# A change to a kernel

A Trainium2 kernel in raw Bass. Each change is traced through the code before it is run; then its result is given, and at the end why.

## The inputs

From the reference program:

~~~python
kernel_name = 'mk_flamingo_gated_d2_seqx_r8_5d1c3a'
~~~

The reference program's inputs, by name, type and shape:

~~~text
x: float32 [64, 64, 256]
ctx_2048: float32 [64, 64, 256]
g_xattn: float32 [2]
g_ffn: float32 [2]
L0_xattn_Wq: float32 [256, 256]
L0_xattn_bq: float32 [256]
L0_xattn_Wk: float32 [256, 256]
L0_xattn_bk: float32 [256]
L0_xattn_Wv: float32 [256, 256]
L0_xattn_bv: float32 [256]
L0_xattn_Wo: float32 [256, 256]
L0_xattn_bo: float32 [256]
L0_ffn_gate_w: float32 [16, 256]
L0_ffn_gate_b: float32 [16]
L0_ffn_w1: float32 [16, 176, 256]
L0_ffn_b1: float32 [16, 176]
L0_ffn_w2: float32 [16, 256, 176]
L0_ffn_b2: float32 [16, 256]
L0_ffn_w3: float32 [16, 176, 256]
L0_ffn_b3: float32 [16, 176]
L0_ffn_ws1: float32 [352, 256]
L0_ffn_bs1: float32 [352]
L0_ffn_ws2: float32 [256, 352]
L0_ffn_bs2: float32 [256]
L0_ffn_ws3: float32 [352, 256]
L0_ffn_bs3: float32 [352]
L1_xattn_w: float32 [256]
L1_xattn_u: float32 [256]
L1_ffn_gate_weight: float32 [64, 256]
L1_ffn_gate_up_weights: float32 [64, 256, 192]
L1_ffn_down_weights: float32 [64, 96, 256]
~~~

## The kernel

This version passes the check below. Parts that the changes do not touch are left out, as marked.

~~~python
from contextlib import ExitStack
import concourse.bass as bass
from concourse import mybir
F32 = mybir.dt.float32
BF16 = mybir.dt.bfloat16
I32 = mybir.dt.int32
U32 = mybir.dt.uint32
ALU = mybir.AluOpType
ACT = mybir.ActivationFunctionType
AX = mybir.AxisListType.X
P = 128
D = 256
# ... lines 13 to 24 left out
SEQ = 64
GB = GS // SEQ
# ... lines 27 to 32 left out
YB = 8
# ... lines 34 to 43 left out
VT = YB
# ... lines 45 to 53 left out
L0 = Layer("a", 16, 6, 176, 2, True)
L1 = Layer("b", 64, 8, 96, 1, False)
MT = max(L0.tiles, L1.tiles)
def flamingo(nc, x, ctxT, gates, wqkvT, bqkv, woT, bo, gate0T, gate0b, exp0, exp0b, sh1T, sh3T, sh2T, shb, bs2,
# ... lines 58 to 65 left out
    with ctx:
# ... lines 67 to 72 left out
        def sem(name):
            return ctx.enter_context(nc.semaphore(name))
# ... lines 75 to 82 left out
        before = sb("before", [P, P], BF16)
# ... lines 84 to 96 left out
        h_y = sb("h_y", [P, YB, D])
        e_xT = h_y[:].rearrange("p (s c a) d -> p s c (a d)", s=2, c=KC)
        ps = ctx.enter_context(nc.psum_tensor("ps", [P, 8, 512], F32))
# ... lines 100 to 188 left out
                s_("gap", [P, (g0_end - nc.sbuf_base) // 4])
            w_all0 = s_("w_all0", [P, L0.E * L0.W])
            assert nc.sbuf_base <= nc.sbuf_top - big, (nc.sbuf_base, nc.sbuf_top - big)
        with ExitStack() as st:
            s_ = sb_in(st)
            s_("h_x", [P, NB, HB, RW])
            s_("routing", [P, (g1_end - nc.sbuf_base) // 4])
            w_n1 = s_("w_n1", [P, GT, D])
            w_wu = s_("w_wu", [P, 2 * KC])
            w_dec = s_("w_dec", [P, KC, GB, SEQ + 1])
            w_k = s_("w_k", [P, KC, GB, SEQ + 1])
            w_v = s_("w_v", [P, 2, KC, GS])
            w_o = s_("w_o", [P, KC, GB, SEQ + 1])
            minus = s_("minus", [P, P])
            w_a2 = s_("w_a2", [P, KC, GB, SEQ + 1])
            w_e2 = s_("w_e2", [P, KC, GB, SEQ + 1])
            w_ex = s_("w_ex", [P, KC, 2, GB, SEQ])
            w_ev = s_("w_ev", [P, GB, SEQ + 1])
            w_max = s_("w_max", [P, KC, GB, SEQ])
            w_p = s_("w_p", [P, KC, GB, SEQ + 1])
            w_q = s_("w_q", [P, KC, GB, SEQ + 1])
            w_n = s_("w_n", [P, KC, GB, SEQ])
            w_d = s_("w_d", [P, KC, GB, SEQ])
            w_m = s_("w_m", [P, GB, SEQ])
            w_y = s_("w_y", [P, KC, GB, SEQ])
            w_end = nc.sbuf_base
            k_a = s_("k_a", [P, GT, L0.K * D])
            assert nc.sbuf_base <= nc.sbuf_top - big, (nc.sbuf_base, nc.sbuf_top - big)
        with ExitStack() as st:
            s_ = sb_in(st)
            s_("h_x", [P, NB, HB, RW])
            c_a = s_("c_a", [P, GT, CHOICES * D])
            c_x = s_("c_x", [P, GT, D])
            assert nc.sbuf_base <= nc.sbuf_top - big
# ... lines 223 to 229 stand in the diff
        const_ready = sem("const_ready")
        tanh_done = sem("tanh_done")
        var_ready = sem("var_ready")
        std_ready = sem("std_ready")
        xn_ready = sem("xn_ready")
        tr_done = sem("tr_done")
        xT_ready = sem("xT_ready")
        ctx_in = [sem(f"ctx_in{s}") for s in range(2)]
        kv_done = sem("kv_done")
        kv_out = sem("kv_out")
        kv_st = [sem(f"kv_st{s}") for s in range(2)]
        q_done = sem("q_done")
        q_out = sem("q_out")
        q_st = sem("q_st")
        pad_zero = sem("pad_zero")
        kq_in = [sem(f"kq_in{s}") for s in range(2)]
        v_in = sem("v_in")
        sc_done = sem("sc_done")
        sub_done = sem("sub_done")
        exp_done = sem("exp_done")
        pt_done = sem("pt_done")
        pt_ready = sem("pt_ready")
        pv_done = sem("pv_done")
        o_done = sem("o_done")
        ot_done = sem("ot_done")
        ot_ready = sem("ot_ready")
        o_st = [sem(f"o_st{s}") for s in range(2)]
        o_in = [sem(f"o_in{s}") for s in range(2)]
        op_done = sem("op_done")
        d_in = sem("d_in")
        bo_in = sem("bo_in")
        gate_in = sem("gate_in")
        shared_in = sem("shared_in")
        void0_st = [sem(f"void0_st{s}") for s in range(2)]
# ... lines 264 to 274 left out
        g_rank = sem("g_rank")
        g_slot = sem("g_slot")
        tiles_done = sem("tiles_done")
        tiles_sum = sem("tiles_sum")
        sh_done = sem("sh_done")
        sh_silu = sem("sh_silu")
        sh_h = sem("sh_h")
        sh_z = sem("sh_z")
        sh_zu = sem("sh_zu")
        lay = {}
        for L in (L0, L1):
            n = L.name
            lay[n] = dict(
                row_st=[sem(f"row_st{n}{s}") for s in range(RS)],
                x_in=[sem(f"x_in{n}{s}") for s in range(NB_OF[n])],
                ix_ready=sem(f"ix_ready{n}"),
                t_done=sem(f"t_done{n}"),
                t_ready=sem(f"t_ready{n}"),
                u_done=sem(f"u_done{n}"),
                b_done=sem(f"b_done{n}"),
                s_done=sem(f"s_done{n}"),
                h_done=sem(f"h_done{n}"),
                ht_done=sem(f"ht_done{n}"),
                ht_ready=sem(f"ht_ready{n}"),
                d_done=sem(f"d_done{n}"),
                y_done=sem(f"y_done{n}"),
                y_st=[sem(f"y_st{n}{s}") for s in range(YB)],
            )
        s_in = [sem(f"s_in{h}") for h in range(2)]
        sx_in = sem("sx_in")
        s_done = sem("s_done")
        c_in = [sem(f"c_in{j}") for j in range(GT)]
        c_done = sem("c_done")
        wk_y = sem("wk_y")
# ... lines 309 to 314 stand in the diff
        t_done = sem("t_done")
        wk_yt = sem("wk_yt")
        wk_yu = sem("wk_yu")
        wk_v = [sem(f"wk_v{s}") for s in range(2)]
        wk_vu = sem("wk_vu")
        wk_in = sem("wk_in")
        wk_var = sem("wk_var")
        wk_std = sem("wk_std")
        wk_xn = sem("wk_xn")
        wk_tr = sem("wk_tr")
        wk_k = sem("wk_k")
        k_in = sem("k_in")
        k_done = sem("k_done")
        w_in = sem("w_in")
        x_st = sem("x_st")
        out_st = sem("out_st")
        void_in = sem("void_in")
        void1_st = sem("void1_st")
        block = ctx.enter_context(nc.Block())
        stages = ["A", "B", "G0", "H0", "M", "H1", "I1"]
        turn_bank = {"a": 2, "b": 4}
        logit_bank = {"a": 2, "b": 7}
        rank_bank = {"a": 3, "b": 7}
        spread = (2, 3, 6)
        done = {"a": 0, "b": NG}
        def tiles_of_groups(L, n):
            return NTOK // NG * L.K // P * n + L.E - 1
        SUM_PARTS = {"a": 6, "b": 5}
        sum_at = {"a": {}, "b": {}}
        place_a = {}
        room = {}
        j = 0
        for t in range(NT - GT):
            late = t // GT == NG - 2
# ... lines 349 to 381 left out
        def results_landed(eng, L):
            for s in range(YB):
                eng.wait_ge(lay[L.name]["y_st"][s], 16 * (L.tiles // YB))
        @block.sync
        def _(sp):
            def load(dst, src):
                sp.dma_start(dst, src).then_inc(in_sem, 16)
# ... lines 389 to 499 left out
            def token_in(t):
                if t % GT == 0:
                    n = tiles_of_groups(L1, t // GT + 1)
                    for s in range(YB):
                        sp.wait_ge(lay["b"]["y_st"][s], 16 * ((n - s + YB - 1) // YB))
# ... lines 505 to 516 left out
            def slots(L):
# ... lines 518 to 521 left out
                if L is L1:
# ... lines 523 to 525 left out
                for m in range(max(n, max(load_at, default=0) + 1)):
# ... lines 527 to 531 left out
                    if L is L0 and nb <= m < nb + L1.tiles // VT:
# ... lines 533 to 586 left out
        def _(pool):
# ... lines 588 to 614 left out
            pool.drain().then_inc(diag_zero, 1)
            def default_copy(i):
                pool.dma_start(default_rows[i], default_tiles).then_inc(void_in, 16)
                pool.wait_ge(void_in, 16 * i + 32)
            for i in range(VOID_A):
                default_copy(i)
            end_stage(pool, "A")
            pool.wait_ge(tanh_done, 1)
            pool.wait_ge(bo_in, 16)
            pool.tensor_tensor(bo_row[:], bo_row[:], tgate[:, 0:1].to_broadcast([P, D]), ALU.mult)
            pool.drain()
            for t in range(0, NT, GT):
                pool.tensor_tensor(x_res[:, t:t + GT, :], x_res[:, t:t + GT, :],
                                   bo_row[:].unsqueeze(1).to_broadcast([P, GT, D]), ALU.add)
            for i in range(VOID_B):
                pool.wait_ge(sc_done, i + 1)
                default_copy(VOID_A + i)
            def numbers(L):
                count(r_l[L.name]["ie"][:], [[1, L.E]])
                pool.drain().then_inc(const_ready, 1)
            def dispatch(L):
                q = lay[L.name]
                for g in range(NG):
                    pool.wait_ge(g_slot, done[L.name] + g + 1)
                    if L is L0 and g >= 2:
                        voids_landed(pool, g)
                    for j in range(GT):
                        for k in range(L.K):
                            pool.indirect_dma_start(
                                xs_d[L.name], bass.IndirectOffsetOnAxis(ap=slot_of[:, g * GT + j, k:k + 1], axis=0),
                                h_x[:, g % NB, j, :], None).then_inc(q["row_st"][g % NB], 16)
            def experts(L):
                q = lay[L.name]
                def body(b):
# ... lines 649 to 655 stand in the diff
                for b in range(0, L.tiles // TD):
                    body(b)
            pool.wait_ge(sc_done, NG)
            numbers(L0)
            end_stage(pool, "B")
            dispatch(L0)
            experts(L0)
            wait_stage(pool, "H0")
            dispatch(L1)
            experts(L1)
            results_landed(pool, L1)
            wait_stage(pool, "I1")
        @block.tensor
        def _(pe):
            for L in (L0, L1):
                for name in ("t_done", "u_done", "ht_done", "d_done"):
                    pe.sem_inc(lay[L.name][name], 2)
            def transposes(g):
                pe.wait_ge(xn_ready, g + 1)
                if g:
                    pe.wait_ge(xT_ready, g)
                for j in range(GT):
                    for c in range(KC):
                        m = pe.transpose(ps[:, c, j * P:(j + 1) * P], n_x[:, g % 2, j, c * P:(c + 1) * P], ident[:])
                m.then_inc(tr_done, 1)
            def projection(j, src):
                for c in range(KC):
                    m = pe.matmul(ps[:, 2 + j, :], a_w[:, (j // KC) * KC + c, (j % KC) * P:(j % KC) * P + P],
                                  src[:, c, :], start=(c == 0), stop=(c == KC - 1))
                return m
            def keys_and_values(g):
                pe.wait_ge(ctx_in[g % 2], 16 * (g // 2) + 16)
                for j in range(2 * KC):
                    if g:
# ... lines 690 to 840 left out
                if g + 2 < NG:
                    turned(L0, g + 2)
                if g + 3 < NG:
                    projected(g + 3)
                if g + 2 < NG:
                    logits(L0, g + 2, e_g0)
                if g and g + 1 < NG:
                    ranks(L0, g + 1)
                shared_down(g)
            experts_of_tiles(L0, 1)
            end_stage(pe, "G0")
            def experts(L, w_all):
                q = lay[L.name]
                h1 = L.H // L.NC
                def tr(i, s, b):
                    nb = NB_OF[L.name]
                    if s % HB == 0:
                        pe.wait_ge(q["x_in"][i // HB % nb], 16 * (i // HB // nb) + 16)
                    for c in range(KC):
                        m = pe.transpose(ps[:, s % 2, c * P:(c + 1) * P],
                                         h_x[:, i // HB % nb, s % HB, c * P:(c + 1) * P], ident[:])
                    m.then_inc(q["t_done"], 1)
                def up(i, s, e):
                    pe.wait_ge(q["t_ready"], i + 3)
                    for c in range(KC):
                        m = pe.matmul(ps[:, 2 + s % 2, 0:2 * L.H], h_xT[:, s % 2, c, :],
                                      w_all[:, bass.ds(e * L.W + c * 2 * L.H, 2 * L.H)],
                                      start=(c == 0), stop=(c == KC - 1))
                    m.then_inc(q["u_done"], 1)
                def turn(i, s):
                    pe.wait_ge(q["h_done"], i + 3)
                    for j in range(L.NC):
                        m = pe.transpose(ps[0:h1, 4 + s % 2, j * P:(j + 1) * P],
                                         h_h[:, s % 2, j * h1:(j + 1) * h1], ident[:])
# ... lines 875 to 881 stand in the diff
                                      w_all[0:w, bass.ds(e * L.W + L.up0 + j * D, D)],
                                      start=(j == 0), stop=(j == L.NC - 1))
                    m.then_inc(q["d_done"], 1)
                last = [None] * 4
                def body(b, first):
                    known = list(last)
                    for s in range(TD):
                        j = TD * b + s
                        tr(j, s, b)
                        if not (first and s < 1):
                            up(j - 1, (s - 1) % TD, known[s + 3])
                        if s % 4 == 0:
                            known += four_experts(pe, L, TD // 4 * b + s // 4)
                        if not (first and s < 2):
                            turn(j - 2, (s - 2) % TD)
                        if not (first and s < 3):
                            down(j - 3, (s - 3) % TD, known[s + 1])
                    last[:] = known[TD:]
                pe.wait_ge(w_in, 16 * w_count[L.name])
                body(0, True)
                for b in range(1, L.tiles // TD):
                    body(b, False)
                n = L.tiles
                known = last
                up(n - 1, (n - 1) % TD, known[3])
                turn(n - 2, (n - 2) % TD)
                down(n - 3, (n - 3) % TD, known[1])
                turn(n - 1, (n - 1) % TD)
                down(n - 2, (n - 2) % TD, known[2])
                down(n - 1, (n - 1) % TD, known[3])
            experts(L0, w_all0)
            end_stage(pe, "H0")
            def last_choices_summed():
                pe.wait_ge(k_in, 16)
                pe.wait_ge(wk_yu, 2)
                for h in range(2):
                    for k in range(L0.K):
                        m = pe.matmul(ps[:, h, :], ident[:], k_a[:, 2 * h:2 * h + 2, k * D:(k + 1) * D],
                                      start=(k == 0), stop=(k == L0.K - 1))
                m.then_inc(k_done, 1)
            def differences(g, c):
                o_prev, o_now = w_o[:, c, :, 0:SEQ], w_o[:, c, :, 1:SEQ + 1]
                key, largest = w_k[:, c, :, 1:SEQ + 1], w_max[:, c]
# ... lines 925 to 931 stand in the diff
            def keys_turned(g):
                pe.wait_ge(wk_xn, g + 1)
                for j in range(GT):
                    for c in range(KC):
                        m = pe.transpose(ps[:, 4 + c, j * P:(j + 1) * P], w_n1[:, j, c * P:(c + 1) * P], ident[:])
                m.then_inc(wk_tr, 1)
            def states_back(g):
                pe.wait_ge(wk_y, g + 1)
                if g:
                    pe.wait_ge(wk_yu, g)
                for j in range(GT):
                    for c in range(KC):
                        m = pe.transpose(ps[:, j // 2, (j % 2) * D + c * P:(j % 2) * D + c * P + P],
                                         w_y[:, c].rearrange("p b t -> p (b t)")[:, j * P:(j + 1) * P], ident[:])
                m.then_inc(wk_yt, 1)
            keys_turned(0)
            pe.wait_ge(wk_in, 48)
            for g in range(NG + 1):
# ... lines 950 to 956 stand in the diff
                if g:
                    turned(L1, g - 1)
                    logits(L1, g - 1, e_g1)
                if g + 1 < NG:
                    keys_turned(g + 1)
                if g:
                    ranks(L1, g - 1)
            experts_of_tiles(L1, 2)
            end_stage(pe, "M")
            experts(L1, w_all1)
            end_stage(pe, "H1")
            end_stage(pe, "I1")
        @block.scalar
        def _(act):
            act.sem_inc(ot_ready, 1)
            for s in range(2):
                act.sem_inc(o_st[s], 16)
            for L in (L0, L1):
                act.sem_inc(lay[L.name]["t_ready"], 2)
                act.sem_inc(lay[L.name]["ht_ready"], 2)
            act.sem_inc(lay["a"]["y_done"], YB)
            kv_v = qkv_d.rearrange("u j (c p) n -> u p (j c) n", p=P)
            def keys_and_values_out(g):
                s = g % 2
                if g >= 2:
                    act.wait_ge(kv_st[s], 16 * (g // 2))
                for j in range(2 * KC):
                    act.wait_ge(kv_done, 2 * KC * g + j + 1)
                    act.activation(a_kv[:, s, j, :], ps[:, 2 + j, :], ACT.Identity, bias=a_b[:, j:j + 1])\
                       .then_inc(kv_out, 1)
                act.wait_ge(kv_out, 2 * KC * (g + 1))
                act.dma_start(kv_v[g, :, 0:2 * KC], a_kv[:, s]).then_inc(kv_st[s], 16)
            def queries_out(g):
                if g:
# ... lines 991 to 1063 left out
                act.wait_ge(sh_h, n + 1)
                act.activation(e_sg[0:w, n % 2, :], ps[0:w, 4 + 2 * (n % 2), :], ACT.Silu, bias=e_b[0:w, q:q + 1])\
                   .then_inc(sh_silu, 1)
            results_out(NG - 2, 0, NG // 2 - 1)
            deviations(L0, 0)
            turned(L0, 0)
            results_out(NG - 1, 1, NG // 2 - 1)
            exponentials_of(L0, 0)
            end_stage(act, "B")
            def voids_in(g):
                if g >= 4:
                    voids_landed(act, g - 2)
                for i in range(voids_of(g), voids_of(g + 1)):
                    act.dma_start(default_rows[i], default_tiles).then_inc(void0_st[g % 2], 16)
            voids_in(2)
            deviations(L0, 1)
            turned(L0, 1)
            exponentials_of(L0, 1)
            voids_in(3)
            deviations(L0, 2)
            for g in range(NG):
                if g + 4 < NG:
                    voids_in(g + 4)
                for q in range(3):
                    shared_gate(g, q)
                if g + 2 < NG:
                    turned(L0, g + 2)
                if g + 3 < NG:
                    deviations(L0, g + 3)
                if g + 2 < NG:
                    exponentials_of(L0, g + 2)
            end_stage(act, "G0")
            def experts(L):
                q = lay[L.name]
# ... lines 1098 to 1104 stand in the diff
                    if L.bias:
# ... lines 1106 to 1117 stand in the diff
                    if t % GT == 0:
                        n = tiles_of_groups(L0, t // GT + 1)
                        for s in range(YB):
                            act.wait_ge(lay["a"]["y_st"][s], 16 * ((n - s + YB - 1) // YB))
                    if t >= 2:
                        act.wait_ge(t_done, t - 1)
                    act.dma_start(h_c[:, t % 2], y_tok[t // GT, :, t % GT, 0:L0.K * D]).then_inc(t_in[t % 2], 16)
                y_tok = y_d["a"][0:NTOK * CHOICES].rearrange("(g j p k) d -> g p j (k d)", j=GT, p=P, k=CHOICES)
                first_tokens = {step: t for t, step in sum_at["a"].items()} if L is L0 else {}
                def result(i):
                    s = i % TD
                    if i >= YB:
                        act.wait_ge(q["y_st"][s % YB], 16 * (i // YB))
                    act.wait_ge(q["ix_ready"], i // HB + 1)
                    act.wait_ge(q["d_done"], i + 3)
                    act.activation(h_y[:, s % YB, :], ps[:, 6 + s % 2, 0:D], ACT.Copy,
                                   scale=h_sum[:, s // HB, s % HB, 0:1]).then_inc(q["y_done"], 1)
                def body(b, first):
                    for s in range(TD):
                        j = TD * b + s
                        tr(j, s)
                        if L is L0 and j >= 4:
                            result(j - 4)
                        if not (first and s < 1):
                            gate(j - 1, (s - 1) % TD)
                        if not (first and s < 2):
                            turn(j - 2, (s - 2) % TD)
                        if j in first_tokens:
                            token_in(first_tokens[j])
                act.preload_act_table(ACT.Silu)
                for b in range(L.tiles // TD):
# ... lines 1149 to 1161 stand in the diff
                act.wait_ge(wk_var, n)
                act.activation(rstd[:, part], mean_v[:, part], ACT.Sqrt).then_inc(wk_std, 1)
            def scaled(g, dst):
                for j in range(GT):
                    t = g * GT + j
                    m = act.activation(dst[:, j, 0:D], x_res[:, t, :], ACT.Identity, bias=mean[:, t:t + 1],
                                       scale=rstd[:, t:t + 1])
                return m
            def keys_normalised(g):
                act.wait_ge(wk_scale, 2 if g == NG - 1 else 1)
                if g:
                    act.wait_ge(wk_tr, g)
                scaled(g, w_n1).then_inc(wk_xn, 1)
            def rows_normalised(g):
                act.wait_ge(g_scale, g + 1)
                scaled(g, h_x[:, g % NB]).then_inc(g_norm, 1)
            def keys_turned(g):
                act.wait_ge(wk_tr, g + 1)
                for c in range(KC):
                    m = act.copy(w_k[:, c, :, 1:SEQ + 1], ps[:, 4 + c, :].rearrange("p (b t) -> p b t", t=SEQ))
                m.then_inc(wk_k, 1)
            def decays(g, c):
                outs = (w_a2[:, c, :, 1:SEQ + 1], w_e2[:, c, :, 1:SEQ + 1], w_ex[:, c, 0], w_ex[:, c, 1])
# ... lines 1185 to 1192 stand in the diff
                        act.activation(outs[v], src, ACT.Exp, bias=shifts[v]).then_inc(wk_exp, 1)
            key_deviations(1, slice(0, NT - GT))
            keys_normalised(0)
            keys_turned(0)
            act.wait_ge(wk_in, 48)
            for g in range(NG + 1):
                if g < NG:
                    decays(g, 0)
                    decays(g, 1)
                if g:
                    deviations(L1, g - 1)
                    rows_normalised(g - 1)
                    if g == 1:
                        results_landed(act, L0)
                    turned(L1, g - 1)
                    exponentials_of(L1, g - 1)
                if g == 3:
                    key_deviations(2, slice(NT - GT, NT))
                if g + 1 < NG:
                    keys_normalised(g + 1)
                    keys_turned(g + 1)
            end_stage(act, "M")
            experts(L1)
            end_stage(act, "H1")
            end_stage(act, "I1")
        @block.vector
        def _(dve):
            dve.sem_inc(sh_h, 2)
            dve.sem_inc(lay["b"]["y_done"], YB)
            for L in (L0, L1):
                dve.sem_inc(lay[L.name]["h_done"], 2)
            def group_stats(g):
                for j in range(GT):
                    t = g * GT + j
                    dve.bn_stats(stats[:, bass.ds(t, 1), :].rearrange("p a k -> p (a k)"),
                                 x_res[:, bass.ds(t, 1), :].rearrange("p a d -> p (a d)"))
            def moments(nth, have_stats=False):
# ... lines 1230 to 1234 left out
                dve.tensor_tensor(tmp_t[:], stats[:, :, 1], stats[:, :, 4], ALU.subtract)
# ... lines 1236 to 1246 left out
            def normed(dst, t):
                return dve.tensor_scalar(dst, x_res[:, bass.ds(t, 1), :].rearrange("p a d -> p (a d)"),
                                         mean[:, bass.ds(t, 1)], rstd[:, bass.ds(t, 1)],
                                         ALU.subtract, ALU.mult)
# ... lines 1251 to 1273 left out
            def less_maxima(g, s, used):
# ... lines 1275 to 1279 left out
                dve.tensor_tensor(probs[:, s].rearrange("p (n g) -> p n g", g=HEADS), by_key,
                                  smax[:].unsqueeze(2).to_broadcast([P, BC * TB, HEADS]), ALU.subtract)\
# ... lines 1282 to 1315 left out
            def moments_from_stats(part, ready):
                dve.drain()
                dve.tensor_tensor(tmp_t[:, part], stats[:, part, 1], stats[:, part, 4], ALU.subtract)
# ... lines 1319 to 1327 left out
            def normalised_rows(L, g):
# ... lines 1329 to 1336 left out
                for j in range(GT):
                    t = g * GT + j
                    m = dve.tensor_scalar(h_x[:, g % NB, j, 0:D], x_res[:, t, :], mean[:, t:t + 1], rstd[:, t:t + 1],
                                          ALU.subtract, ALU.mult)
                m.then_inc(g_norm, 1)
            def less_largest(L, g):
# ... lines 1343 to 1347 left out
                dve.tensor_tensor(r["p"][:], raw, r["t1"][:].unsqueeze(2).to_broadcast(shape), ALU.subtract)\
                   .then_inc(g_less, 1)
            def chosen_experts(L, g):
# ... lines 1351 to 1361 left out
                if L is L0:
# ... lines 1363 to 1370 left out
                if L is L0:
# ... lines 1372 to 1399 left out
            def slots_of(L, g):
# ... lines 1401 to 1418 left out
                dve.tensor_tensor(r["new"][:], K[:], K0[:], ALU.subtract)
# ... lines 1420 to 1425 left out
                dve.tensor_tensor(r["d"][:], end[:], K[:], ALU.subtract)
                dve.tensor_tensor(r["dg"][:], end[:], ident[:, 0:E], ALU.mult)
                dve.drain()
                dve.scalar_tensor_tensor(r["d"][:], r["d"][:], float(P), r["off"][:], ALU.mult, ALU.subtract)
# ... lines 1430 to 1442 left out
                dve.scalar_tensor_tensor(r["lim"][:], K[:], float(P), cnt[:], ALU.mult, ALU.subtract)
# ... lines 1444 to 1532 left out
                if g + 2 < NG:
                    chosen_experts(L0, g + 2)
                if g + 3 < NG:
                    normalised_rows(L0, g + 3)
            tiles_of_experts(L0, 1)
            dve.drain().then_inc(front_free, 1)
            end_stage(dve, "G0")
            def experts(L):
                q = lay[L.name]
                nb = NB_OF[L.name]
                def compare(i):
                    slot = i // HB % nb
                    dve.wait_ge(q["x_in"][slot], 16 * (i // HB // nb) + 16)
                    dve.tensor_tensor(h_oh[:, :, 0:CHOICES], h_x[:, slot, :, D:D + CHOICES],
                                      tile_ef[:, bass.ds(i, HB)].unsqueeze(2).to_broadcast([P, HB, CHOICES]),
                                      ALU.is_equal)
                def pick(i):
                    dve.drain()
                    dve.tensor_tensor(h_mw[:], h_x[:, i // HB % nb, :, D + CHOICES:RW].rearrange("p j (v k) -> p j v k", v=2),
                                      h_oh[:].unsqueeze(2).to_broadcast([P, HB, 2, CH1]), ALU.mult)
                def place_of(m, nth):
                    dve.drain()
                    if L is L0 and nth >= NB:
                        dve.wait_ge(q["y_done"], YB + HB * (nth - 1))
                    dve.reduce_sum(h_sum[:, m].rearrange("p j v -> p (j v)"),
                                   h_mw[:].rearrange("p j v k -> p (j v) k"), AX)
                    dve.drain()
                    dve.tensor_copy(h_ix[:, HB * m:HB * m + HB], h_sum[:, m, :, 1]).then_inc(q["ix_ready"], 1)
                    dve.drain()
                def hidden(i, s, e):
                    if L.bias:
                        dve.wait_ge(q["u_done"], i + 3)
                        dve.tensor_tensor(h_gu[:, s % 2, :], ps[:, 2 + s % 2, 0:2 * L.H],
                                          w_bias[:, bass.ds(e * 2 * L.H, 2 * L.H)], ALU.add).then_inc(q["b_done"], 1)
                        for t, part in adds_at.get(i, []):
# ... lines 1568 to 1581 stand in the diff
                       .then_inc(q["y_done"], 1)
                adds_at = {}
                if L is L0:
                    for (t, part), j in place_a.items():
                        adds_at.setdefault(j, []).append((t, part))
                else:
                    for t, step in sum_at["b"].items():
                        for part in range(SUM_PARTS["b"]):
                            adds_at.setdefault(step + part, []).append((t, part))
                def first_add_token(t, part):
                    c = h_c[:, t % 2]
                    if part < 2:
                        half, three = slice(part * 384, part * 384 + 384), slice(768 + part * 384, 1152 + part * 384)
                        dve.wait_ge(t_in[t % 2], 16 * (t // 2) + 16)
                        dve.tensor_tensor(c[:, half], c[:, half], c[:, three], ALU.add)
                    elif part < 4:
                        dve.drain()
                        dve.tensor_tensor(c[:, 0:D], c[:, 0:D], c[:, (part - 1) * D:part * D], ALU.add)
                    elif part == 4:
                        dve.drain()
                        dve.scalar_tensor_tensor(x_res[:, t, :], c[:, 0:D], tgate[:, 2:3], x_res[:, t, :],
                                                 ALU.mult, ALU.add).then_inc(t_done, 1)
                    else:
                        dve.drain()
                        dve.bn_stats(stats[:, t, :], x_res[:, t, :])
                def add_token(t, part):
                    gate = tgate[:, 3:4]
                    x_t = s_x[:, t % 2, :]
                    if part < 2:
                        a = halves[part]
                        dve.wait_ge(s_in[part], 16 * t + 16)
                        dve.tensor_tensor(a[:, 0:2 * D], a[:, 0:2 * D], a[:, 2 * D:4 * D], ALU.add)
                    elif part == 2:
                        dve.drain()
# ... lines 1616 to 1625 left out
                def body(b, first):
                    known = last + [None] * TD
                    for s in range(TD):
# ... lines 1629 to 1633 left out
                        if L is L1 and not (first and s < 3):
                            used = TD // YB * b + (s - 3) // YB
                            result(j - 3, (s - 3) % TD, None if first and s < 3 + YB else used)
# ... lines 1637 to 1642 left out
                        if L is L1:
# ... lines 1644 to 1652 left out
                used = n // YB - 1
                if L is L1:
                    result(n - 3, (n - 3) % TD, used)
                hidden(n - 1, (n - 1) % TD, last[3])
                if L is L1:
                    result(n - 2, (n - 2) % TD, used)
                    result(n - 1, (n - 1) % TD, used)
                if L is L0:
                    for j in sorted(adds_at):
                        if j >= n:
                            for t, part in adds_at[j]:
                                first_add_token(t, part)
            dve.memset(h_hT[:], 1.0)
            dve.wait_ge(in_sem, 16 * n_load["H0"])
            dve.drain()
            experts(L0)
            moments_from_stats(slice(0, NT - GT), wk_var)
            end_stage(dve, "H0")
            def last_choices_added():
                g = NG - 1
                dve.wait_ge(k_done, 1)
                dve.scalar_tensor_tensor(group_of(g, x_res), ps[:, 0:2, :].rearrange("p a n -> p (a n)"),
                                         tgate[:, 2:3], group_of(g, x_res), ALU.mult, ALU.add)
                dve.drain()
                moments_of(g, wk_var)
            def scale_of(part):
                dve.reciprocal(rstd[:, part], rstd[:, part])
                dve.drain()
                return dve.scalar_tensor_tensor(mean[:, part], mean[:, part], -1.0, rstd[:, part], ALU.mult, ALU.mult)
            def key_scales(n, part):
                dve.wait_ge(wk_std, n)
                scale_of(part).then_inc(wk_scale, 1)
            def row_scales(g):
                part = slice(g * GT, g * GT + GT)
                if g >= NB:
                    dve.wait_ge(lay["b"]["row_st"][g % NB], 16 * GT * L1.K * (g // NB))
                dve.tensor_copy(h_x[:, g % NB, :, RW - CH1 - 1:RW], tail[:, part, :])
                dve.wait_ge(g_std, NG + g + 1)
                scale_of(part).then_inc(g_scale, 1)
            def flat(ap):
                return ap.rearrange("p b t -> p (b t)")
            def exponents(g, c):
                dve.drain()
# ... lines 1696 to 1706 stand in the diff
                dve.wait_ge(wk_exp, 4 * (2 * g + c + 1))
                if c == 0:
                    dve.wait_ge(wk_v[g % 2], 16 * (g // 2) + 16)
                dve.tensor_tensor(w_ev[:, :, 1:SEQ + 1], w_e2[:, c, :, 1:SEQ + 1], val, ALU.mult)
                dve.tensor_tensor_scan(flat(w_q[:, c]), flat(w_a2[:, c]), flat(w_e2[:, c]), 0.0, ALU.mult, ALU.add)
                m = dve.tensor_tensor(w_m[:], w_ex[:, c, 1], val, ALU.mult)
                if c == KC - 1:
                    m.then_inc(wk_vu, 1)
                dve.drain()
                dve.tensor_tensor_scan(flat(w_p[:, c]), flat(w_a2[:, c]), flat(w_ev[:]), 0.0, ALU.mult, ALU.add)
                dve.tensor_tensor(w_d[:, c], w_ex[:, c, 0], w_q[:, c, :, 0:SEQ], ALU.mult)
                dve.drain()
                dve.tensor_tensor(w_n[:, c], w_ex[:, c, 0], w_p[:, c, :, 0:SEQ], ALU.mult)
                dve.tensor_tensor(w_d[:, c], w_d[:, c], w_ex[:, c, 1], ALU.add)
                dve.drain()
                dve.tensor_tensor(w_n[:, c], w_n[:, c], w_m[:], ALU.add)
            def denominators(g, c):
                dve.drain()
                dve.reciprocal(w_d[:, c], w_d[:, c])
            def divided(g):
                dve.drain()
                if g:
                    dve.wait_ge(wk_yt, g)
                for c in range(KC):
                    m = dve.tensor_tensor(w_y[:, c], w_n[:, c], w_d[:, c], ALU.mult)
                m.then_inc(wk_y, 1)
            def residual(g):
                dve.wait_ge(wk_yt, g + 1)
                dve.scalar_tensor_tensor(group_of(g, x_res), ps[:, 0:2, :].rearrange("p a n -> p (a n)"),
                                         tgate[:, 1:2], group_of(g, x_res), ALU.mult, ALU.add).then_inc(wk_yu, 1)
                dve.drain()
                moments_of(g)
            key_scales(1, slice(0, NT - GT))
            results_landed(dve, L0)
            no_rows_yet(L1)
            for c in range(KC):
                dve.memset(w_dec[:, c, :, 0:1], LOW)
                dve.memset(w_k[:, c, :, 0:1], LOW)
                dve.memset(w_a2[:, c, :, 0:1], 0.0)
                dve.memset(w_e2[:, c, :, 0:1], 0.0)
            dve.memset(w_ev[:, :, 0:1], 0.0)
            dve.memset(w_max[:], 1.0)
            dve.wait_ge(wk_in, 48)
            dve.tensor_scalar(minus[:], ident[:], -1.0, None, ALU.mult)
            dve.drain()
            for c in range(KC):
                dve.tensor_scalar(w_dec[:, c, :, 1:SEQ + 1], w_max[:, c], w_wu[:, c:c + 1], None, ALU.mult)
            dve.drain()
# ... lines 1755 to 1760 stand in the diff
                    residual(g - 1)
                if g < NG:
                    exponents(g, 1)
                    over_time(g, 0)
                    denominators(g, 0)
                if g:
                    row_scales(g - 1)
                if g < NG:
                    over_time(g, 1)
                if g == 4:
                    key_scales(2, slice(NT - GT, NT))
                if g < NG:
                    denominators(g, 1)
                if g == 2:
                    last_choices_added()
                if g:
                    less_largest(L1, g - 1)
                if g < NG:
                    divided(g)
                if g:
                    chosen_experts(L1, g - 1)
                if g == NG:
                    slots_of(L1, g - 1)
            tiles_of_experts(L1, 2)
            end_stage(dve, "M")
            experts(L1)
            end_stage(dve, "H1")
            for j in range(GT):
                dve.wait_ge(c_in[j], 32)
                dve.tensor_tensor(c_a[:, j, 0:4 * D], c_a[:, j, 0:4 * D], c_a[:, j, 4 * D:8 * D], ALU.add)
                dve.drain()
                dve.tensor_tensor(c_a[:, j, 0:2 * D], c_a[:, j, 0:2 * D], c_a[:, j, 2 * D:4 * D], ALU.add)
                dve.drain()
                dve.tensor_tensor(c_a[:, j, 0:D], c_a[:, j, 0:D], c_a[:, j, D:2 * D], ALU.add)
# ... lines 1795 to 1844 left out
~~~

## The check

Each version is built for the chip and then run in the instruction-level simulator with its race detector on. The run must end, and the outputs must be finite and agree with the reference within bounds. A version can fail by a data race, a semaphore race, a deadlock, NaN or inf, wrong values, a read of memory that it has not written, or a refusal by the build. The simulator fills memory that was never written with NaN and refuses most reads of bytes that still belong to an earlier tile.

## Change 1, to the kernel above

~~~diff
--- before.py
+++ after.py
@@ -223,7 +223,6 @@
         free_first = -(-(w_end - w1_base) // (L1.W * 4))
         weight_parts = [(free_first, in_front), (0, free_first), (in_front, L1.E)]
         stage_done = sem("stage_done")
-        spacer = sem("spacer")
         in_sem = sem("in_sem")
         in_count = [0]
         x_in = [sem(f"x_in{q}") for q in range(4)]
@@ -309,6 +308,7 @@
         wk_t = sem("wk_t")
         wk_less = sem("wk_less")
         wk_exp = sem("wk_exp")
+        first_less = sem("first_less")
         wk_scale = sem("wk_scale")
         g_scale = sem("g_scale")
         t_in = [sem(f"t_in{s}") for s in range(2)]
@@ -649,7 +649,6 @@
                     for s in range(TD):
                         i = TD * b + s
                         pool.wait_ge(q["y_done"], i + YB + 1)
-                        pool.sem_inc(spacer, 1)
                         pool.indirect_dma_start(
                             y_d[L.name], bass.IndirectOffsetOnAxis(ap=h_ix[:, s:s + 1], axis=0),
                             h_y[:, s % YB, :], None).then_inc(q["y_st"][s % YB], 16)
@@ -875,7 +874,6 @@
                     m.then_inc(q["ht_done"], 1)
                 def down(i, s, e):
                     pe.wait_ge(q["ht_ready"], i + 3)
-                    pe.wait_ge(q["y_done"], i + YB - 1)
                     for j in range(L.NC):
                         w = h1 + (1 if L.bias and j == 0 else 0)
                         m = pe.matmul(ps[:, 6 + s % 2, 0:D], h_hT[0:w, s % 2, j, :],
@@ -925,7 +923,7 @@
                 pe.wait_ge(wk_t, 2 * g + c + 1)
                 for v, (a, b) in enumerate(((o_prev, o_now), (key, o_now), (o_prev, largest), (key, largest))):
                     n = 4 * (2 * g + c) + v
-                    if n >= 3:
+                    if n >= 7:
                         pe.wait_ge(wk_exp, n - 2)
                     pe.matmul(ps[:, spread[n % 3], :], ident[:], a, start=True, stop=False)
                     pe.matmul(ps[:, spread[n % 3], :], minus[:], b, start=False, stop=True).then_inc(wk_less, 1)
@@ -950,7 +948,8 @@
                 if g:
                     states_back(g - 1)
                 if g < NG:
-                    differences(g, 0)
+                    if g:
+                        differences(g, 0)
                     differences(g, 1)
                 if g == 2:
                     last_choices_summed()
@@ -1098,7 +1097,6 @@
                 h1 = L.H // L.NC
                 def tr(i, s):
                     act.wait_ge(q["t_done"], i + 3)
-                    act.wait_ge(q["u_done"], i + 1)
                     act.copy(h_xT[:, s % 2].rearrange("p c n -> p (c n)"), ps[:, s % 2, 0:D])\
                        .then_inc(q["t_ready"], 1)
                 def gate(i, s):
@@ -1106,12 +1104,10 @@
                         act.wait_ge(q["b_done"], i + 1)
                     else:
                         act.wait_ge(q["u_done"], i + 3)
-                    act.wait_ge(q["h_done"], i + 1)
                     src = h_gu[:, s % 2, 0:L.H] if L.bias else ps[:, 2 + s % 2, 0:L.H]
                     act.activation(h_sg[:, s % 2, 0:L.H], src, ACT.Silu).then_inc(q["s_done"], 1)
                 def turn(i, s):
                     act.wait_ge(q["ht_done"], i + 3)
-                    act.wait_ge(q["d_done"], i + 1)
                     act.copy(h_hT[0:h1, s % 2, 0:L.NC, :].rearrange("p j n -> p (j n)"),
                              ps[0:h1, 4 + s % 2, 0:L.NC * P]).then_inc(q["ht_ready"], 1)
                 def token_in(t):
@@ -1149,13 +1145,15 @@
                     body(b, b == 0)
                 n = L.tiles
                 gate(n - 1, (n - 1) % TD)
+                if L is L0:
+                    result(n - 4)
                 turn(n - 2, (n - 2) % TD)
                 if L is L0:
-                    result(n - 4)
+                    result(n - 3)
                 turn(n - 1, (n - 1) % TD)
                 if L is L0:
-                    for i in range(n - 3, n):
-                        result(i)
+                    result(n - 2)
+                    result(n - 1)
             experts(L0)
             end_stage(act, "H0")
             def key_deviations(n, part):
@@ -1185,8 +1183,12 @@
                 shifts = (w_wu[:, c:c + 1], None, None, w_wu[:, KC + c:KC + c + 1])
                 for v in range(4):
                     n = 4 * (2 * g + c) + v
-                    src = ps[:, spread[n % 3], :].rearrange("p (b t) -> p b t", t=SEQ)
-                    act.wait_ge(wk_less, n + 1)
+                    if n < 4:
+                        src = outs[v]
+                        act.wait_ge(first_less, n + 1)
+                    else:
+                        src = ps[:, spread[n % 3], :].rearrange("p (b t) -> p b t", t=SEQ)
+                        act.wait_ge(wk_less, n - 3)
                     if shifts[v] is None:
                         act.activation(outs[v], src, ACT.Exp).then_inc(wk_exp, 1)
                     else:
@@ -1568,14 +1570,12 @@
                             first_add_token(t, part)
                         dve.drain()
                     src = h_gu[:, s % 2, L.H:2 * L.H] if L.bias else ps[:, 2 + s % 2, L.H:2 * L.H]
-                    dve.wait_ge(q["ht_done"], i + 1)
                     dve.wait_ge(q["s_done"], i + 1)
                     dve.tensor_tensor(h_h[:, s % 2, 0:L.H], src, h_sg[:, s % 2, 0:L.H], ALU.mult)\
                        .then_inc(q["h_done"], 1)
                 def result(i, s, used):
                     if used is not None:
                         dve.wait_ge(q["y_st"][s % YB], 16 * used)
-                        dve.sem_inc(spacer, 1)
                     dve.wait_ge(q["d_done"], i + 3)
                     dve.tensor_scalar(h_y[:, s % YB, :], ps[:, 6 + s % 2, 0:D],
                                       h_sum[:, s // HB, s % HB, 0:1], None, ALU.mult)\
@@ -1696,11 +1696,19 @@
                 if c == 0:
                     dve.wait_ge(wk_k, g + 1)
                 if g:
-                    dve.wait_ge(wk_less, 4 * (2 * (g - 1) + c + 1))
+                    dve.wait_ge(wk_less, 4 * (2 * (g - 1) + c))
+                    dve.wait_ge(wk_exp, 4)
                 dve.tensor_tensor_scan(flat(w_o[:, c]), flat(w_dec[:, c]), flat(w_k[:, c]), 0.0, ALU.add, ALU.max)
                 dve.drain()
                 dve.scalar_tensor_tensor(w_max[:, c], w_k[:, c, :, 1:SEQ + 1], w_wu[:, KC + c:KC + c + 1],
                                          w_o[:, c, :, 0:SEQ], ALU.add, ALU.max).then_inc(wk_t, 1)
+            def first_differences():
+                dve.drain()
+                o_prev, o_now = w_o[:, 0, :, 0:SEQ], w_o[:, 0, :, 1:SEQ + 1]
+                key, largest = w_k[:, 0, :, 1:SEQ + 1], w_max[:, 0]
+                outs = (w_a2[:, 0, :, 1:SEQ + 1], w_e2[:, 0, :, 1:SEQ + 1], w_ex[:, 0, 0], w_ex[:, 0, 1])
+                for dst, (a, b) in zip(outs, ((o_prev, o_now), (key, o_now), (o_prev, largest), (key, largest))):
+                    dve.tensor_tensor(dst, a, b, ALU.subtract).then_inc(first_less, 1)
             def over_time(g, c):
                 val = w_v[:, g % 2, c, :].rearrange("p (b t) -> p b t", t=SEQ)
                 dve.drain()
@@ -1755,6 +1763,8 @@
             for g in range(NG + 1):
                 if g < NG:
                     exponents(g, 0)
+                if g == 0:
+                    first_differences()
                 if g >= 2:
                     slots_of(L1, g - 2)
                 if g:
~~~

### Trace

1. The hunks in order.
- `spacer` is dropped and `first_less` added, so the semaphore total is unchanged.
- Pool expert loop: `pool.sem_inc(spacer, 1)` goes.
- PE `down`: wait on `y_done` goes (banks 6, 7).
- PE `differences`: the `wk_exp` wait starts at n=7 (banks 2, 3, 6).
- PE main loop: `differences(0, 0)` is skipped.
- ACT `tr`, `gate`, `turn`: waits on `u_done`, `h_done`, `d_done` go (`h_xT`, `h_sg`, `h_hT`).
- ACT expert tail: the last results are interleaved differently with `turn`.
- ACT `decays`: n<4 reads `outs[v]` after `first_less`; later n waits `wk_less` at n-3.
- DVE `hidden`: `ht_done` wait goes (`h_h`). DVE `result`: spacer goes.
- DVE `exponents`: `wk_less` threshold lowered by 4, plus `wk_exp` 4.
- DVE `first_differences` is added and called at g=0.

2. Spacer. No printed wait reads it. In the pool loop `pool.wait_ge(q["y_done"], i + YB + 1)` now stands directly before the indirect DMA, the shape `dispatch` has with `g_slot`. In DVE `result` two waits now follow each other, as `row_scales` and `exponents` also permit. No ordering is lost, since nothing waited on it.

3. `down`, L0. Can down(i) overwrite bank 6+i%2 before result(i-2) has read it? The old threshold i+7, with 8 seeded, meant i-1 results. What remains is `ht_ready >= i+3`: with 2 seeded, ACT turn(i) is done. In the ACT body, step j runs tr(j), result(j-4), gate(j-1), turn(j-2). Turn(i) falls at j=i+2, where result(i-2) was issued just before it. For i=2: step 4 has result(0), then turn(2). The Trainium skill calls ACT strict FIFO, and the kernel's own `m.then_inc` on the last of several copies uses the same order. The tail is now gate(n-1), result(n-4), turn(n-2), result(n-3), turn(n-1), result(n-2), result(n-1). Turn(n-2) follows result(n-4) and turn(n-1) follows result(n-3). Under the old tail, result(n-3) stood after turn(n-1); the reordering is what closes this place.

4. Does that tail deadlock? Result(n-4) needs down(n-4), in PE's last body step, which needs turn(n-4) from ACT step n-2: done. Result(n-3) needs down(n-3), which PE reaches after up(n-1) and turn(n-2). PE turn(n-2) needs hidden(n-2), and up(n-1) needs tr(n-1); both precede. Down(n-3) needs ACT turn(n-3), at step n-1. ACT turn(n-1) then needs PE turn(n-1), which follows down(n-3) and needs hidden(n-1), fed by gate(n-1) already issued. The `y_st` waits concern tiles eight earlier, whose results are issued. No cycle.

5. `down`, L1. Result is on DVE. Down(i) follows ACT turn(i), which follows PE turn(i), which waits `h_done` of hidden(i). Is result(i-2) ahead of hidden(i) on DVE? The printed tail has `result(n - 3...)` before `hidden(n - 1...)`, and the body prints `result(j - 3...)`; the line calling hidden in the body is left out. If the body keeps the tail's order, hidden(j-1) follows result(j-3), that is, hidden(i) after result(i-2). No printed line contradicts it; this is the one place resting on an unprinted line.

6. `tr`: `h_xT[:, s % 2]` is rewritten at i; up(i-2) must have read it. `t_done >= i+3` means PE tr(i) is done. PE step i-1 holds up(i-2), before step i's tr(i), and the skill has matmuls start and complete in program order. For i=2: tr(2) at step 2, up(0) at step 1. Holds.

7. `gate`: `h_sg[:, s % 2]` was read by hidden(i-2). L0 waits `b_done >= i+1`, set by the add in hidden(i), which is on DVE after hidden(i-2)'s multiply. L1 waits `u_done >= i+3`: up(i) at PE step i+1, after step i's turn(i-2), which waited `h_done` i+1, meaning hidden(i-2). For up(n-1) in the tail, turn(n-3) in step n-1 precedes. Ordered both ways.

8. `turn` on ACT: `h_hT` was read by down(i-2). PE turn(i) is at step i+2 and down(i-2) at step i+1. In the tail, turn(n-1) follows down(n-3). `ht_done` therefore covers it.

9. `hidden`: `h_h[:, s % 2]` was read by PE turn(i-2). `s_done >= i+1` means gate(i), which followed up(i) directly (L1) or through `b_done` after DVE's own `u_done` wait (L0). Up(i) at step i+1 follows turn(i-2) at step i. Covered.

10. Count of `wk_less`. Skipping the first four increments makes difference n (n≥4) the (n-3)th. ACT waits n-3: n=4 waits 1, n=7 waits 4, n=8 waits 5. DVE `exponents(1,0)` waits 0, `(1,1)` waits 4 for (0,1), `(2,0)` waits 8 for (1,0). Each covers the previous PE reads of that c. For (1,0) the previous readers are `first_differences` on DVE itself, earlier in its order, and `wk_exp` 4 was already awaited in `over_time(0,0)`.

11. Banks. n=4,5,6 use spread[1], [2], [0], banks 3, 6, 2, all first uses in stage M; n=7 reuses bank 3 and waits `wk_exp` 5, exp n=4. n=8 uses bank 6 and waits 6, exp n=5. The first four exps never read PSUM, so no wait is owed to them. Other users in M take banks 0, 1, 4, 5, 7. Previous-stage readers are separated by `end_stage`.

12. `first_differences`. After `exponents(0,0)` it drains, so `w_o` and `w_max` are visible, and `w_k` came with `wk_k` 1. Operands are all [P, GB, SEQ] in F32 SBUF, full partitions, so no quadrant mismatch. The four formulas match PE's identity/minus pairs in the same order. `w_ex` and `w_a2` are written here before ACT reads them at `first_less` n+1; ACT's Exp is in place, same AP. The first `first_less` wait is 1, the last 4, one producer.

13. Could ACT overwrite inputs or outputs early? `keys_turned(1)` writes `w_k` after `decays(0,0)` (first_less 4: DVE reads done) and `decays(0,1)` (wk_less 4: PE reads done). `decays(1,0)` overwrites `w_a2[:,0]` only after differences(1,0), which needs `wk_t` 3 from `exponents(1,0)`, later on DVE than `over_time(0,0)`. PE still sees `minus` through `wk_t` 2.

14. Deadlock in M: DVE runs exponents(0,0), first_differences, exponents(0,1) without a wait on ACT's decays; ACT then gets first_less, PE gets `wk_t` 2, and n=7 waits only on exp n=4. Progress holds.

15. Every removed wait has a replacing order. The riskiest access is PE's write of bank 6+s%2 in `down`, closed for L0 by result(i-2) before turn(i) on ACT. The forecast is a pass, with the unprinted L1 body as residual doubt.

Verdict before the run: it passes the check (chance of passing: 85 in 100).

### Result

The version passed the check.

## Why change 1 passed

A near version failed with a data race:

~~~text
PsumBankConflict: PSUM bank conflict (core 0): PE WRITE(ps) and the earlier Activation READ(ps) both use PSUM bank 6, partitions 0-31, and nothing orders them: the earlier instruction is Activation instruction #1042 and engine PE is only synchronized with Activation instructions through #1041.
Prior Instruction I-28558 : ACT Activation wait:S[d_donea]>=207 out=[dt.float32@h_y_1_set+1024:[[2048, 128], [1, 256]]] in=[dt.float32@ps_set+3072:[[4096, 128], [1, 256]], 0, dt.float32@h_sum_1_set+24:[[32, 128], [1, 1]], 0] func=ActivationFunctionType.Copy  update:S[y_donea]++1
[cut]
~~~

From that version to this one:

~~~diff
--- before.py
+++ after.py
@@ -1146,7 +1146,8 @@
                 n = L.tiles
                 gate(n - 1, (n - 1) % TD)
+                if L is L0:
+                    result(n - 4)
                 turn(n - 2, (n - 2) % TD)
                 if L is L0:
-                    result(n - 4)
                     result(n - 3)
                 turn(n - 1, (n - 1) % TD)
~~~

The tightest place is the L0 expert tail. The change removes `pe.wait_ge(q["y_done"], i + YB - 1)` from `down`, so nothing now makes PE wait directly for ACT's read of bank `6 + s % 2`. What remains is `pe.wait_ge(q["ht_ready"], i + 3)`, met by ACT's `turn(i)`. It covers the read only if `result(i-2)` stands before `turn(i)` on ACT. The body keeps that order: step i+2 issues `result(j - 4)`, then `turn(j - 2)`. In the tail, `result(n - 4)` now precedes `turn(n - 2)`, and `result(n - 3)` precedes `turn(n - 1)`.

The near version had `result(n - 4)` after `turn(n - 2)`. Its message names an ACT Copy waiting `S[d_donea]>=207`, that is `result(204)`, reading bank 6 as #1042, with PE synchronised only through #1041. This fits n = 208, a value not printed. #1041 is then likely `turn(206)`, and the PE write likely `down(206)`. Moving that one call, under its own `if L is L0:`, puts the read before the copy that PE waits on.

The rule comes from the code and the message: a wait on the increment of an ACT compute instruction covers ACT's earlier compute instructions, not the next one. The Trainium skill adds that TensorE and ScalarE may not use one bank and quadrant at once. In the kernel before the change, the `y_done` wait protected the same bank.

On a chip. No chip run of this version is shown, and a pass in the simulator leaves that open.

The trace in hindsight. Step 3 decided it: it found that `result(n - 4)` must precede `turn(n - 2)` and `result(n - 3)` must precede `turn(n - 1)`. The near run confirms the first of these; the second was not run in the wrong order.

Step 2 is false where it says two waits follow each other "as `row_scales` and `exponents` also permit". In `row_scales` a `dve.tensor_copy` stands between the two waits; only `exponents` has adjacent ones. Nothing rests on it.

Step 5 rested on the unprinted call of `hidden` in the L1 body, and step 11's bank list on the unprinted bodies of `turned`, `logits` and `ranks`. Step 5 is therefore false where it calls itself the one place resting on an unprinted line. The pass shows no conflict there in the simulator. The recounts in steps 10 and 11 hold.

To carry over. When a direct wait is removed because another engine's later increment already implies it, check in the loop and in the unrolled tail that the read to be protected is issued before the instruction that makes that increment.
